# A change to a kernel

A Trainium2 kernel in Tile for eight cores. Each change is traced through the code before it is run; then its result is given, and at the end why.

## The inputs

From the reference program:

~~~python
kernel_name = 'mk_decoder_preln_d1_seqx_r4_f80cf7'
~~~

The reference program's inputs, by name, type and shape, before any split over the cores:

~~~text
x: bfloat16 [4, 512, 256]
ctx_1024: bfloat16 [4, 512, 256]
L0_attn_w_qkv: bfloat16 [256, 3072]
L0_attn_w_out: bfloat16 [1024, 256]
L0_ffn_w_router: bfloat16 [256, 8]
L0_ffn_w1: bfloat16 [8, 256, 512]
L0_ffn_w3: bfloat16 [8, 256, 512]
L0_ffn_w2: bfloat16 [8, 512, 256]
L0_ffn_sw1: bfloat16 [256, 512]
L0_ffn_sw3: bfloat16 [256, 512]
L0_ffn_sw2: bfloat16 [512, 256]
~~~

## The kernel

This version passes the check below.

~~~python
import numpy as np
import ml_dtypes
import concourse.bass as bass
import concourse.tile as tile
from concourse import mybir
from concourse.libnrt import PhysicalAddress, get_dma_mask_from_physical, logical_to_physical_core_id
from concourse.kernels.custom_comms.operand import DstId, remote_transfer
F32 = mybir.dt.float32
BF = mybir.dt.bfloat16
HF = mybir.dt.float16
ACTF = mybir.ActivationFunctionType
ALU = mybir.AluOpType
EPS = 1e-5
def input_shard_spec():
    b = ("core_a", "core_b")
    return {"x": (b, None, None), "ctx_1024": (b, None, None)}
def _consts():
    p = np.arange(128)[:, None]
    i = np.arange(64)[None, :]
    lo = p < 64
    q = np.where(lo, p, p - 64)
    b1 = np.where(lo, q <= i, q >= i + 1)
    b2 = np.where(lo, q >= i + 1, q <= i)
    mask = np.concatenate([b1, b2], axis=1).astype(np.float32)
    bf = np.concatenate([np.eye(128, dtype=np.float32), mask], axis=1).astype(ml_dtypes.bfloat16)
    f = np.zeros((128, 4), np.float32)
    f[:, 0] = ((np.arange(128) // 16) % 2 == 0)
    f[:, 1] = ((np.arange(128) // 16) % 2 == 1)
    f[:, 2] = -0.5
    f[:, 3] = 1.0
    vs = np.zeros((8, 64, 1), np.float32)
    vs[1::2] = 1.0
    return bf, f, vs
def kernel(tc, ins, outs):
    nc = tc.nc
    x, ctx = ins["x"], ins["ctx_1024"]
    wqkv, wout = ins["L0_attn_w_qkv"], ins["L0_attn_w_out"]
    wr = ins["L0_ffn_w_router"]
    w1, w3, w2 = ins["L0_ffn_w1"], ins["L0_ffn_w3"], ins["L0_ffn_w2"]
    sw1, sw3, sw2 = ins["L0_ffn_sw1"], ins["L0_ffn_sw3"], ins["L0_ffn_sw2"]
    out = outs[0]
    cb, cf, cv = _consts()
    cb_d, cf_d, cv_d = nc.inline_tensor(cb, name="cb"), nc.inline_tensor(cf, name="cf"), nc.inline_tensor(cv, name="cv")
    from contextlib import ExitStack
    with ExitStack() as es:
        W = es.enter_context(tc.sbuf_pool(name="W", bufs=1))
        P2 = es.enter_context(tc.sbuf_pool(name="P2", bufs=2))
        P3 = es.enter_context(tc.sbuf_pool(name="P3", bufs=4))
        PS = es.enter_context(tc.psum_pool(name="PS", bufs=6))
        PA = es.enter_context(tc.psum_pool(name="PA", bufs=2))
        def ps(shape, dt=F32):
            return PS.tile(shape, dt, tag="ps", name="ps")
        def pa(shape):
            return PA.tile(shape, F32, tag="pa", name="pa")
        pid = nc.sync.partition_id()
        par = pid & 1
        xo = W.tile([128, 2, 256], BF, name="xo")
        xh = W.tile([128, 256], BF, name="xh")
        nc.sync.dma_start(out=xo[:], in_=x[0, bass.ds(par * 256, 256), :].rearrange("(t p) d -> p t d", p=128))
        nc.sync.dma_start(out=xh[64:128, :], in_=x[0, bass.ds(par * 192, 64), :])
        cbt = W.tile([128, 256], BF, name="cbt")
        cft = W.tile([128, 4], F32, name="cft")
        vst = W.tile([128, 1], F32, name="vst")
        nc.gpsimd.dma_start(out=cbt[:], in_=cb_d[:, :])
        nc.gpsimd.dma_start(out=cft[:], in_=cf_d[:, :])
        nc.sync.dma_start(out=vst[64:128, :], in_=cv_d[bass.ds(pid, 1), :, :].rearrange("o p f -> (o p) f"))
        identh = W.tile([128, 128], HF, name='identh')
        nc.vector.tensor_copy(out=identh[:], in_=cbt[:, 0:128])
        ident, mask = cbt[:, 0:128], cbt[:, 128:256]
        wq = {}
        for i, (nm, c0) in enumerate((("q0", 0), ("k0", 1024), ("v0", 2048), ("q1", 512), ("k1", 1536), ("v1", 2560))):
            t_ = W.tile([128, 2, 512], BF, name="w" + nm)
            (nc.scalar if i < 3 else nc.sync).dma_start(
                out=t_[:], in_=wqkv[:, c0:c0 + 512].rearrange("(k p) n -> p k n", p=128))
            wq[nm] = t_
        ctxt = W.tile([128, 4, 256], BF, name="ctxt")
        nc.sync.dma_start(out=ctxt[:], in_=ctx[0, :, :].rearrange("(k p) d -> p k d", p=128))
        wo = W.tile([128, 8, 256], BF, name="wo")
        nc.sync.dma_start(out=wo[:], in_=wout[:, :].rearrange("(c p) n -> p c n", p=128))
        wrt = W.tile([128, 2, 8], BF, name="wrt")
        nc.sync.dma_start(out=wrt[:], in_=wr[:, :].rearrange("(k p) n -> p k n", p=128))
        ew = []
        for e in (8, 0, 1, 2, 3, 4, 5, 6, 7):
            a = W.tile([128, 2, 512], BF, name=f"w1_{e}")
            b = W.tile([128, 2, 512], BF, name=f"w3_{e}")
            c = W.tile([128, 4, 256], BF, name=f"w2_{e}")
            s1, s3, s2 = (sw1[:, :], sw3[:, :], sw2[:, :]) if e == 8 else (w1[e], w3[e], w2[e])
            nc.sync.dma_start(out=a[:], in_=s1.rearrange("(k p) n -> p k n", p=128))
            nc.sync.dma_start(out=b[:], in_=s3.rearrange("(k p) n -> p k n", p=128))
            nc.sync.dma_start(out=c[:], in_=s2.rearrange("(k p) n -> p k n", p=128))
            ew.append((e, a, b, c))
        def ln(src, n0, n1, dst):
            st = P3.tile([128, 6], F32, tag="st", name="st")
            mv = P3.tile([128, 2], F32, tag="mv", name="mv")
            rs = P3.tile([128, 1], F32, tag="rs", name="rs")
            s = slice(n0, n1)
            nc.vector.bn_stats(out=st[s], in_=src)
            nc.vector.bn_aggr(out=mv[s], in_=st[s])
            nc.vector.tensor_scalar_add(mv[s, 1:2], mv[s, 1:2], EPS)
            nc.gpsimd.tensor_tensor(out=rs[s], in0=mv[s, 1:2], in1=cft[s, 2:3], op=ALU.pow)
            nc.vector.tensor_scalar(out=dst, in0=src, scalar1=mv[s, 0:1], scalar2=rs[s], op0=ALU.subtract, op1=ALU.mult)
        flip = [0]
        def evac(dst, src):
            flip[0] ^= 1
            if flip[0]:
                nc.scalar.copy(out=dst, in_=src)
            else:
                nc.vector.tensor_copy(out=dst, in_=src)
        ctxp = W.tile([128, 4, 16, 17], BF, name="ctxp")
        nc.gpsimd.memset(ctxp[:, :, :, 16:17], 1.0)
        nc.gpsimd.tensor_copy(out=ctxp[:, :, :, 0:16], in_=ctxt[:].rearrange("p k (h d) -> p k h d", d=16))
        xn = W.tile([128, 3, 256], HF, name="xn")
        xT = W.tile([128, 2, 320], HF, name="xT")
        for i, (src, a, b) in enumerate(((xo[:, 0, :], 0, 128), (xh[64:128, :], 64, 128), (xo[:, 1, :], 0, 128))):
            ln(src, a, b, xn[a:b, i, :])
            tp = ps([128, 2, 128], HF)
            n = b - a
            for k in range(2):
                nc.tensor.transpose(tp[:, k, 0:n], xn[a:b, i, k * 128:(k + 1) * 128], identh[a:b, a:b])
            o = (64, 0, 192)[i]
            evac(xT[:, :, o:o + n], tp[:, :, 0:n])
        qT = W.tile([128, 8, 256], HF, name="qT")
        kT = W.tile([128, 8, 320], HF, name="kT")
        V = [W.tile([128, 16, 65], BF, name=f"V{t}") for t in range(2)]
        VA = [W.tile([128, 16, 65], BF, name=f"VA{t}") for t in range(2)]
        for t in range(2):
            nc.gpsimd.memset(V[t][:, :, 64:65], 1.0)
        def qk(g):
            for m2 in range(2):
                q_ps = ps([128, 2, 256])
                for j in range(2):
                    m = m2 * 2 + j
                    for k in range(2):
                        nc.tensor.matmul(q_ps[:, j, :], lhsT=wq[f"q{g}"][:, k, m * 128:(m + 1) * 128],
                                         rhs=xT[:, k, 64:320], start=(j == 0 and k == 0), stop=(k == 1), skip_group_check=True)
                evac(qT[:, g * 4 + m2 * 2:g * 4 + m2 * 2 + 2, :], q_ps[:])
            for m in range(4):
                k_ps = ps([128, 320])
                for k in range(2):
                    nc.tensor.matmul(k_ps[:], lhsT=wq[f"k{g}"][:, k, m * 128:(m + 1) * 128],
                                     rhs=xT[:, k, :], start=(k == 0), stop=(k == 1))
                evac(kT[:, g * 4 + m, :], k_ps[:])
        def vproj(g):
            hs = slice(g * 8, g * 8 + 8)
            for t in range(2):
                v_ps = ps([128, 8, 64])
                for k in range(2):
                    nc.tensor.matmul(v_ps[:], lhsT=xT[:, k, 64 + t * 128:192 + t * 128], rhs=wq[f"v{g}"][:, k, :],
                                     start=(k == 0), stop=(k == 1))
                evac(V[t][:, hs, 0:64], v_ps[:])
            h_ps = ps([128, 8, 64])
            for k in range(2):
                nc.tensor.matmul(h_ps[64:128], lhsT=xT[:, k, 0:64], rhs=wq[f"v{g}"][:, k, :],
                                 start=(k == 0), stop=(k == 1))
            nc.vector.tensor_scalar_mul(VA[0][64:128, hs, 0:64], h_ps[64:128], vst[64:128])
            nc.vector.tensor_copy(out=VA[0][64:128, hs, 64:65], in_=vst[64:128, None, :].to_broadcast([64, 8, 1]))
            nc.gpsimd.tensor_copy(out=VA[0][0:64, hs, :], in_=V[0][0:64, hs, :])
            nc.gpsimd.tensor_copy(out=VA[1][64:128, hs, :], in_=V[0][64:128, hs, :])
            nc.gpsimd.tensor_copy(out=VA[1][0:64, hs, :], in_=V[1][0:64, hs, :])
        ao = [W.tile([128, 16, 64], BF, name=f"ao{t}") for t in range(2)]
        def win(t, g):
            sE = ps([128, 4, 128])
            sO = ps([128, 4, 128])
            for idx in range(4):
                m = g * 4 + idx
                for pr, s_ in ((0, sE), (1, sO)):
                    r = slice(pr * 64, pr * 64 + 64)
                    qs = t * 128
                    ko = 64 * (2 * t)
                    nc.tensor.matmul(s_[0:64, idx, :], lhsT=kT[r, m, ko + 64:ko + 128], rhs=qT[r, m, qs:qs + 128],
                                     start=(idx == 0), stop=True, skip_group_check=True)
                    nc.tensor.matmul(s_[64:128, idx, 0:64], lhsT=kT[r, m, ko:ko + 64], rhs=qT[r, m, qs:qs + 64],
                                     start=(idx == 0), stop=True, skip_group_check=True)
                    nc.tensor.matmul(s_[64:128, idx, 64:128], lhsT=kT[r, m, ko + 128:ko + 192], rhs=qT[r, m, qs + 64:qs + 128],
                                     start=False, stop=True, skip_group_check=True)
            pt = P2.tile([128, 2, 4, 128], BF, tag="pw", name="pw")
            for pr, s_ in ((0, sE), (1, sO)):
                nc.scalar.activation(out=pt[:, pr], in_=s_[:], func=ACTF.Exp, scale=0.125)
            nc.vector.tensor_mul(out=pt[:], in0=pt[:], in1=mask[:, None, None, :].to_broadcast([128, 2, 4, 128]))
            for hh in range(2):
                o_ps = ps([128, 4, 65])
                first = [True, True]
                for i4 in range(4):
                    idx, pr = hh * 2 + i4 // 2, i4 % 2
                    h = g * 8 + 2 * idx + pr
                    for b, v_ in ((0, VA[t]), (1, V[t])):
                        nc.tensor.matmul(o_ps[b * 64:b * 64 + 64, i4, :], lhsT=pt[:, pr, idx, b * 64:b * 64 + 64],
                                         rhs=v_[:, h, :], start=first[b], stop=True, skip_group_check=True)
                        first[b] = False
                rc = P3.tile([128, 4, 1], F32, tag="rc", name="rc")
                nc.vector.reciprocal(out=rc[:], in_=o_ps[:, :, 64:65])
                h0 = g * 8 + hh * 4
                nc.vector.tensor_mul(out=ao[t][:, h0:h0 + 4, :], in0=o_ps[:, :, 0:64], in1=rc[:].to_broadcast([128, 4, 64]))
        x1 = [W.tile([128, 256], F32, name=f"x1_{t}") for t in range(2)]
        x2 = [W.tile([128, 256], F32, name=f"x2_{t}") for t in range(2)]
        q2T = [W.tile([128, 2, 128], HF, name=f"q2T{t}") for t in range(2)]
        xfT = [W.tile([128, 2, 128], HF, name=f"xfT{t}") for t in range(2)]
        def lnT(src, dst):
            n_ = P2.tile([128, 256], HF, tag="lnn", name="lnn")
            ln(src, 0, 128, n_[:])
            tp = ps([128, 2, 128], HF)
            for k in range(2):
                nc.tensor.transpose(tp[:, k, :], n_[:, k * 128:(k + 1) * 128], identh)
            evac(dst, tp[:])
        def outproj(t):
            aT = P2.tile([128, 8, 128], BF, tag="aT", name="aT")
            tp = ps([128, 8, 128], BF)
            aof = ao[t][:].rearrange("p h d -> p (h d)")
            for c in range(8):
                nc.tensor.transpose(tp[:, c, :], aof[:, c * 128:(c + 1) * 128], ident)
            evac(aT[:, 0:4], tp[:, 0:4])
            evac(aT[:, 4:8], tp[:, 4:8])
            y = ps([128, 256])
            for c in range(8):
                nc.tensor.matmul(y[:], lhsT=aT[:, c, :], rhs=wo[:, c, :], start=(c == 0), stop=(c == 7))
            nc.vector.tensor_add(out=x1[t][:], in0=xo[:, t, :], in1=y[:])
            lnT(x1[t][:], q2T[t][:])
        cT = [W.tile([128, 2, 512], BF, name=f"cT{i}") for i in range(2)]
        def ctxprep():
            for half in range(2):
                tp = ps([128, 4, 128], BF)
                for kt in range(4):
                    nc.tensor.transpose(tp[:, kt, :], ctxt[:, kt, half * 128:(half + 1) * 128], ident)
                nc.scalar.mul(out=cT[0][:, half, :], in_=tp[:].rearrange("p a b -> p (a b)"), mul=cft[:, 0:1])
                nc.vector.tensor_scalar_mul(cT[1][:, half, :], tp[:].rearrange("p a b -> p (a b)"), cft[:, 1:2])
        def xattn(t):
            o_ps = pa([128, 16, 17])
            first = True
            for kt in range(4):
                for r in range(4):
                    s_ = ps([128, 4, 128])
                    rs_ = slice(32 * r, 32 * r + 32)
                    for i4 in range(4):
                        half, pr = i4 // 2, i4 % 2
                        nc.tensor.matmul(s_[:, i4, :], lhsT=cT[pr][rs_, half, kt * 128:(kt + 1) * 128],
                                         rhs=q2T[t][rs_, half, :], start=(i4 == 0), stop=True, skip_group_check=True,
                                         tile_position=(32 * r, 0))
                    pt = P3.tile([128, 4, 128], BF, tag="px", name="px")
                    nc.scalar.activation(out=pt[:], in_=s_[:], func=ACTF.Exp, scale=0.25)
                    for i4 in range(4):
                        half, pr = i4 // 2, i4 % 2
                        h = half * 8 + 2 * r + pr
                        nc.tensor.matmul(o_ps[:, h, :], lhsT=pt[:, i4, :], rhs=ctxp[:, kt, h, :],
                                         start=first, stop=(kt == 3), skip_group_check=True)
                        first = False
            rc = P3.tile([128, 16, 1], F32, tag="rcx", name="rcx")
            nc.vector.reciprocal(out=rc[:], in_=o_ps[:, :, 16:17])
            ox = P2.tile([128, 16, 16], F32, tag="ox", name="ox")
            nc.vector.tensor_mul(out=ox[:], in0=o_ps[:, :, 0:16], in1=rc[:].to_broadcast([128, 16, 16]))
            nc.vector.tensor_add(out=x2[t][:], in0=x1[t][:], in1=ox[:].rearrange("p h d -> p (h d)"))
            lnT(x2[t][:], xfT[t][:])
        NEG = -3.0e38
        def router(t):
            l_ps = ps([128, 8])
            for k in range(2):
                nc.tensor.matmul(l_ps[:], lhsT=xfT[t][:, k, :], rhs=wrt[:, k, :], start=(k == 0), stop=(k == 1))
            l = P2.tile([128, 8], F32, tag="l", name="l")
            nc.vector.tensor_copy(out=l[:], in_=l_ps[:])
            mx = P2.tile([128, 8], F32, tag="mx", name="mx")
            nc.vector.max(out=mx[:], in_=l[:])
            nm = P2.tile([128, 1], F32, tag="nm", name="nm")
            nc.vector.tensor_scalar_mul(nm[:], mx[:, 0:1], -1.0)
            ex = P2.tile([128, 8], F32, tag="ex", name="ex")
            nc.scalar.activation(out=ex[:], in_=l[:], func=ACTF.Exp, bias=nm[:])
            mr = P2.tile([128, 8], F32, tag="mr", name="mr")
            nc.vector.memset(mx[:, 2:8], NEG)
            nc.vector.match_replace(out=mr[:], in_to_replace=mx[:], in_values=l[:], imm_value=NEG)
            sel = P2.tile([128, 8], F32, tag="sel", name="sel")
            nc.vector.tensor_tensor(out=sel[:], in0=l[:], in1=mr[:], op=ALU.not_equal)
            cw = P2.tile([128, 8], F32, tag="cw", name="cw")
            sm = P2.tile([128, 1], F32, tag="sm", name="sm")
            nc.vector.scalar_tensor_tensor(out=cw[:], in0=ex[:], scalar=0.5, in1=sel[:], op0=ALU.mult, op1=ALU.mult, accum_out=sm[:])
            nc.vector.tensor_scalar_mul(sm[:], sm[:], 2.0)
            nc.vector.reciprocal(out=sm[:], in_=sm[:])
            cwb = P2.tile([128, 8], BF, tag="cwb", name="cwb")
            nc.vector.tensor_scalar_mul(cwb[:], cw[:], sm[:])
            bc = P2.tile([128, 8, 128], BF, tag="bc", name="bc")
            for hh in range(2):
                b_ps = ps([128, 4, 128])
                for j in range(4):
                    e = hh * 4 + j
                    nc.tensor.matmul(b_ps[:, j, :], lhsT=cwb[:, e:e + 1].to_broadcast([128, 128]), rhs=ident,
                                     start=(j == 0), stop=True, skip_group_check=True)
                evac(bc[:, hh * 4:hh * 4 + 4, :], b_ps[:])
            return bc
        osb = W.tile([128, 2, 256], BF, name="osb")
        def moe(t):
            xh_ = P2.tile([128, 2, 128], BF, tag="xs", name="xs", bufs=4)
            nc.vector.tensor_scalar_mul(xh_[:], xfT[t][:], 0.5)
            y = pa([128, 256])
            bc = None
            first = True
            for e, a, b, c in ew:
                if e == 8:
                    xs = xh_
                else:
                    if bc is None:
                        bc = router(t)
                    xs = P2.tile([128, 2, 128], BF, tag="xs", name="xs", bufs=4)
                    nc.vector.tensor_mul(out=xs[:], in0=xfT[t][:], in1=bc[:, e, None, :].to_broadcast([128, 2, 128]))
                h1 = ps([128, 4, 128])
                h3 = ps([128, 4, 128])
                for m in range(4):
                    for k in range(2):
                        nc.tensor.matmul(h1[:, m, :], lhsT=a[:, k, m * 128:(m + 1) * 128], rhs=xfT[t][:, k, :],
                                         start=(m == 0 and k == 0), stop=(k == 1), skip_group_check=True)
                for m in range(4):
                    for k in range(2):
                        nc.tensor.matmul(h3[:, m, :], lhsT=b[:, k, m * 128:(m + 1) * 128], rhs=xs[:, k, :],
                                         start=(m == 0 and k == 0), stop=(k == 1), skip_group_check=True)
                th = P3.tile([128, 4, 128], BF, tag="th", name="th")
                nc.scalar.activation(out=th[:], in_=h1[:], func=ACTF.Tanh, scale=0.5)
                u = P3.tile([128, 4, 128], BF, tag="u", name="u")
                nc.vector.scalar_tensor_tensor(out=u[:], in0=th[:], scalar=1.0, in1=h1[:], op0=ALU.add, op1=ALU.mult)
                g = P3.tile([128, 4, 128], BF, tag="g", name="g")
                nc.vector.tensor_mul(out=g[:], in0=u[:], in1=h3[:])
                for m in range(4):
                    nc.tensor.matmul(y[:], lhsT=g[:, m, :], rhs=c[:, m, :], start=first, stop=(e == 7 and m == 3))
                    first = False
            nc.vector.tensor_add(out=osb[:, t, :], in0=x2[t][:], in1=y[:])
        qk(0)
        vproj(0)
        ctxprep()
        win(0, 0)
        qk(1)
        vproj(1)
        win(0, 1)
        outproj(0)
        win(1, 0)
        win(1, 1)
        outproj(1)
        xattn(0)
        xattn(1)
        moe(0)
        moe(1)
        gath = W.tile([128, 8, 512], BF, name="gath")
        of = out[:, :, :].rearrange("b (h t p) d -> p (b h) t d", h=2, t=2, p=128)
        nc.sync.dma_start(out=of[:, 0], in_=osb[:])
        groups = [list(range(8))]
        with tc.collective(replica_groups=groups, shared_outs=[gath[:]], sems=1) as cc:
            for arm in tc.SwitchCoreId([mybir.EngineType.Pool, mybir.EngineType.SP], n=512):
                rank = arm.logical % 8
                n4 = arm.node_id_4 if hasattr(arm, "node_id_4") else 0
                dst0 = logical_to_physical_core_id(arm.logical - rank, n4, trn_type="TRN2")
                if rank == 0:
                    cc.wait_entry_barrier(synchronizes=[gath[:]])
                    tot = 0
                    for r in range(1, 8):
                        ph = logical_to_physical_core_id(arm.logical - rank + r, n4, trn_type="TRN2")
                        tot += get_dma_mask_from_physical(ph, dst0).bit_count()
                    cc.wait_inc(cc.sems[0], tot, acquire=[gath[:]])
                    nc.sync.dma_start(out=of[:, 1:8], in_=gath[:, 1:8, :].rearrange("p r (t d) -> p r t d", t=2))
                else:
                    pa_ = PhysicalAddress.from_phys(dst0)
                    cc.remote_dma(gath[:, rank, :], osb[:].rearrange("p t d -> p (t d)"), remote_sem=cc.sems[0],
                                  pid=pa_.pnc, routing_id=pa_.rid,
                                  dma_engine_mask=get_dma_mask_from_physical(arm.pa.phys, dst0))
~~~

## The check

Each version is built for the chip and then run in the instruction-level simulator with its race detector on. The run must end, and the outputs must be finite and agree with the reference within bounds. A version can fail by a data race, a semaphore race, a deadlock, NaN or inf, wrong values, a read of memory that it has not written, or a refusal by the build. The simulator fills memory that was never written with NaN and refuses most reads of bytes that still belong to an earlier tile. Tile gives a tile its slot at its first write; tiles of one tag take their slots in the order in which the code first writes them, while other ready work may be reordered; a deadlock over slots is found when the kernel is built.

## Change 1, to the kernel above

~~~diff
--- before.py
+++ after.py
@@ -68,11 +68,16 @@
         nc.vector.tensor_copy(out=identh[:], in_=cbt[:, 0:128])
         ident, mask = cbt[:, 0:128], cbt[:, 128:256]
         wq = {}
-        for i, (nm, c0) in enumerate((("q0", 0), ("k0", 1024), ("v0", 2048), ("q1", 512), ("k1", 1536), ("v1", 2560))):
+        def wload(nm, c0, eng):
             t_ = W.tile([128, 2, 512], BF, name="w" + nm)
-            (nc.scalar if i < 3 else nc.sync).dma_start(
-                out=t_[:], in_=wqkv[:, c0:c0 + 512].rearrange("(k p) n -> p k n", p=128))
+            eng.dma_start(out=t_[:], in_=wqkv[:, c0:c0 + 512].rearrange("(k p) n -> p k n", p=128))
             wq[nm] = t_
+        wload("q0", 0, nc.scalar)
+        wload("k0", 1024, nc.scalar)
+        wload("v0", 2048, nc.sync)
+        wload("q1", 512, nc.sync)
+        wload("k1", 1536, nc.sync)
+        wload("v1", 2560, nc.sync)
         ctxt = W.tile([128, 4, 256], BF, name="ctxt")
         nc.sync.dma_start(out=ctxt[:], in_=ctx[0, :, :].rearrange("(k p) d -> p k d", p=128))
         wo = W.tile([128, 8, 256], BF, name="wo")
@@ -89,84 +94,95 @@
             nc.sync.dma_start(out=b[:], in_=s3.rearrange("(k p) n -> p k n", p=128))
             nc.sync.dma_start(out=c[:], in_=s2.rearrange("(k p) n -> p k n", p=128))
             ew.append((e, a, b, c))
-        def ln(src, n0, n1, dst):
+        def lnstat(src, s):
             st = P3.tile([128, 6], F32, tag="st", name="st")
             mv = P3.tile([128, 2], F32, tag="mv", name="mv")
             rs = P3.tile([128, 1], F32, tag="rs", name="rs")
-            s = slice(n0, n1)
             nc.vector.bn_stats(out=st[s], in_=src)
             nc.vector.bn_aggr(out=mv[s], in_=st[s])
             nc.vector.tensor_scalar_add(mv[s, 1:2], mv[s, 1:2], EPS)
             nc.gpsimd.tensor_tensor(out=rs[s], in0=mv[s, 1:2], in1=cft[s, 2:3], op=ALU.pow)
+            return mv, rs
+        def lnapply(src, s, mv, rs, dst):
             nc.vector.tensor_scalar(out=dst, in0=src, scalar1=mv[s, 0:1], scalar2=rs[s], op0=ALU.subtract, op1=ALU.mult)
-        flip = [0]
-        def evac(dst, src):
-            flip[0] ^= 1
-            if flip[0]:
+        def evac(eng, dst, src):
+            if eng == "a":
                 nc.scalar.copy(out=dst, in_=src)
             else:
                 nc.vector.tensor_copy(out=dst, in_=src)
+        wz = W.tile([128, 512], BF, name="wz")
+        nc.vector.memset(wz[:], 0.0)
+        wps = ps([128, 512])
+        for _ in range(12):
+            nc.tensor.matmul(wps[:], lhsT=wz[:, 0:128], rhs=wz[:], start=True, stop=True)
         ctxp = W.tile([128, 4, 16, 17], BF, name="ctxp")
+        V = [W.tile([128, 16, 65], BF, name=f"V{t}") for t in range(2)]
+        VA = [W.tile([128, 16, 65], BF, name=f"VA{t}") for t in range(2)]
+        for t in range(2):
+            nc.gpsimd.memset(V[t][:, :, 64:65], 1.0)
         nc.gpsimd.memset(ctxp[:, :, :, 16:17], 1.0)
-        nc.gpsimd.tensor_copy(out=ctxp[:, :, :, 0:16], in_=ctxt[:].rearrange("p k (h d) -> p k h d", d=16))
         xn = W.tile([128, 3, 256], HF, name="xn")
         xT = W.tile([128, 2, 320], HF, name="xT")
-        for i, (src, a, b) in enumerate(((xo[:, 0, :], 0, 128), (xh[64:128, :], 64, 128), (xo[:, 1, :], 0, 128))):
-            ln(src, a, b, xn[a:b, i, :])
+        parts = ((xo[:, 0, :], 0, 128), (xh[64:128, :], 64, 128), (xo[:, 1, :], 0, 128))
+        stats = [lnstat(src, slice(a, b)) for src, a, b in parts]
+        for i, (src, a, b) in enumerate(parts):
+            lnapply(src, slice(a, b), *stats[i], xn[a:b, i, :])
             tp = ps([128, 2, 128], HF)
             n = b - a
             for k in range(2):
                 nc.tensor.transpose(tp[:, k, 0:n], xn[a:b, i, k * 128:(k + 1) * 128], identh[a:b, a:b])
             o = (64, 0, 192)[i]
-            evac(xT[:, :, o:o + n], tp[:, :, 0:n])
+            evac("ada"[i], xT[:, :, o:o + n], tp[:, :, 0:n])
+        nc.vector.tensor_copy(out=VA[0][64:128, :, 64:65], in_=vst[64:128, None, :].to_broadcast([64, 16, 1]))
+        nc.gpsimd.tensor_copy(out=ctxp[:, :, :, 0:16], in_=ctxt[:].rearrange("p k (h d) -> p k h d", d=16))
         qT = W.tile([128, 8, 256], HF, name="qT")
         kT = W.tile([128, 8, 320], HF, name="kT")
-        V = [W.tile([128, 16, 65], BF, name=f"V{t}") for t in range(2)]
-        VA = [W.tile([128, 16, 65], BF, name=f"VA{t}") for t in range(2)]
-        for t in range(2):
-            nc.gpsimd.memset(V[t][:, :, 64:65], 1.0)
-        def qk(g):
-            for m2 in range(2):
-                q_ps = ps([128, 2, 256])
-                for j in range(2):
-                    m = m2 * 2 + j
-                    for k in range(2):
-                        nc.tensor.matmul(q_ps[:, j, :], lhsT=wq[f"q{g}"][:, k, m * 128:(m + 1) * 128],
-                                         rhs=xT[:, k, 64:320], start=(j == 0 and k == 0), stop=(k == 1), skip_group_check=True)
-                evac(qT[:, g * 4 + m2 * 2:g * 4 + m2 * 2 + 2, :], q_ps[:])
-            for m in range(4):
-                k_ps = ps([128, 320])
+        def proj(dst, w, g, c0, c1, ms, eng):
+            n = c1 - c0
+            p_ = ps([128, len(ms), n])
+            for j, m in enumerate(ms):
                 for k in range(2):
-                    nc.tensor.matmul(k_ps[:], lhsT=wq[f"k{g}"][:, k, m * 128:(m + 1) * 128],
-                                     rhs=xT[:, k, :], start=(k == 0), stop=(k == 1))
-                evac(kT[:, g * 4 + m, :], k_ps[:])
-        def vproj(g):
+                    nc.tensor.matmul(p_[:, j, :], lhsT=w[:, k, m * 128:(m + 1) * 128], rhs=xT[:, k, c0:c1],
+                                     start=(j == 0 and k == 0), stop=(k == 1), skip_group_check=True)
+            return p_
+        def Q(g, t, eng):
+            p_ = proj(qT, wq[f"q{g}"], g, 64 + t * 128, 192 + t * 128, range(4), eng)
+            evac(eng, qT[:, g * 4:g * 4 + 4, t * 128:t * 128 + 128], p_[:])
+        def K(g, t, eng):
+            if t == 0:
+                for i in range(2):
+                    p_ = proj(kT, wq[f"k{g}"], g, 0, 192, (2 * i, 2 * i + 1), eng)
+                    evac("ad"[i] if eng == "x" else eng, kT[:, g * 4 + 2 * i:g * 4 + 2 * i + 2, 0:192], p_[:])
+            else:
+                p_ = proj(kT, wq[f"k{g}"], g, 192, 320, range(4), eng)
+                evac(eng, kT[:, g * 4:g * 4 + 4, 192:320], p_[:])
+        def Vp(g, t, eng):
             hs = slice(g * 8, g * 8 + 8)
-            for t in range(2):
-                v_ps = ps([128, 8, 64])
+            v_ps = ps([128, 8, 64])
+            for k in range(2):
+                nc.tensor.matmul(v_ps[:], lhsT=xT[:, k, 64 + t * 128:192 + t * 128], rhs=wq[f"v{g}"][:, k, :],
+                                 start=(k == 0), stop=(k == 1))
+            evac(eng, V[t][:, hs, 0:64], v_ps[:])
+            if t == 0:
+                h_ps = ps([128, 8, 64])
                 for k in range(2):
-                    nc.tensor.matmul(v_ps[:], lhsT=xT[:, k, 64 + t * 128:192 + t * 128], rhs=wq[f"v{g}"][:, k, :],
+                    nc.tensor.matmul(h_ps[64:128], lhsT=xT[:, k, 0:64], rhs=wq[f"v{g}"][:, k, :],
                                      start=(k == 0), stop=(k == 1))
-                evac(V[t][:, hs, 0:64], v_ps[:])
-            h_ps = ps([128, 8, 64])
-            for k in range(2):
-                nc.tensor.matmul(h_ps[64:128], lhsT=xT[:, k, 0:64], rhs=wq[f"v{g}"][:, k, :],
-                                 start=(k == 0), stop=(k == 1))
-            nc.vector.tensor_scalar_mul(VA[0][64:128, hs, 0:64], h_ps[64:128], vst[64:128])
-            nc.vector.tensor_copy(out=VA[0][64:128, hs, 64:65], in_=vst[64:128, None, :].to_broadcast([64, 8, 1]))
-            nc.gpsimd.tensor_copy(out=VA[0][0:64, hs, :], in_=V[0][0:64, hs, :])
-            nc.gpsimd.tensor_copy(out=VA[1][64:128, hs, :], in_=V[0][64:128, hs, :])
-            nc.gpsimd.tensor_copy(out=VA[1][0:64, hs, :], in_=V[1][0:64, hs, :])
+                nc.vector.tensor_scalar_mul(VA[0][64:128, hs, 0:64], h_ps[64:128], vst[64:128])
+                nc.gpsimd.tensor_copy(out=VA[0][0:64, hs, :], in_=V[0][0:64, hs, :])
+                nc.gpsimd.tensor_copy(out=VA[1][64:128, hs, :], in_=V[0][64:128, hs, :])
+            else:
+                nc.gpsimd.tensor_copy(out=VA[1][0:64, hs, :], in_=V[1][0:64, hs, :])
         ao = [W.tile([128, 16, 64], BF, name=f"ao{t}") for t in range(2)]
-        def win(t, g):
+        pts = {}
+        def winS(t, g):
             sE = ps([128, 4, 128])
             sO = ps([128, 4, 128])
+            qs, ko = t * 128, 128 * t
             for idx in range(4):
                 m = g * 4 + idx
                 for pr, s_ in ((0, sE), (1, sO)):
                     r = slice(pr * 64, pr * 64 + 64)
-                    qs = t * 128
-                    ko = 64 * (2 * t)
                     nc.tensor.matmul(s_[0:64, idx, :], lhsT=kT[r, m, ko + 64:ko + 128], rhs=qT[r, m, qs:qs + 128],
                                      start=(idx == 0), stop=True, skip_group_check=True)
                     nc.tensor.matmul(s_[64:128, idx, 0:64], lhsT=kT[r, m, ko:ko + 64], rhs=qT[r, m, qs:qs + 64],
@@ -177,6 +193,9 @@
             for pr, s_ in ((0, sE), (1, sO)):
                 nc.scalar.activation(out=pt[:, pr], in_=s_[:], func=ACTF.Exp, scale=0.125)
             nc.vector.tensor_mul(out=pt[:], in0=pt[:], in1=mask[:, None, None, :].to_broadcast([128, 2, 4, 128]))
+            pts[t, g] = pt
+        def winPV(t, g):
+            pt = pts[t, g]
             for hh in range(2):
                 o_ps = ps([128, 4, 65])
                 first = [True, True]
@@ -195,26 +214,36 @@
         x2 = [W.tile([128, 256], F32, name=f"x2_{t}") for t in range(2)]
         q2T = [W.tile([128, 2, 128], HF, name=f"q2T{t}") for t in range(2)]
         xfT = [W.tile([128, 2, 128], HF, name=f"xfT{t}") for t in range(2)]
-        def lnT(src, dst):
+        lnn = {}
+        def lnA(src, key):
             n_ = P2.tile([128, 256], HF, tag="lnn", name="lnn")
-            ln(src, 0, 128, n_[:])
+            s = slice(0, 128)
+            lnapply(src, s, *lnstat(src, s), n_[:])
+            lnn[key] = n_
+        def lnB(key, dst, eng):
+            n_ = lnn[key]
             tp = ps([128, 2, 128], HF)
             for k in range(2):
                 nc.tensor.transpose(tp[:, k, :], n_[:, k * 128:(k + 1) * 128], identh)
-            evac(dst, tp[:])
-        def outproj(t):
+            evac(eng, dst, tp[:])
+        aTs = {}
+        def outT(t, engs):
             aT = P2.tile([128, 8, 128], BF, tag="aT", name="aT")
-            tp = ps([128, 8, 128], BF)
             aof = ao[t][:].rearrange("p h d -> p (h d)")
-            for c in range(8):
-                nc.tensor.transpose(tp[:, c, :], aof[:, c * 128:(c + 1) * 128], ident)
-            evac(aT[:, 0:4], tp[:, 0:4])
-            evac(aT[:, 4:8], tp[:, 4:8])
+            for hf in range(2):
+                tp = ps([128, 4, 128], BF)
+                for c in range(4):
+                    cc_ = hf * 4 + c
+                    nc.tensor.transpose(tp[:, c, :], aof[:, cc_ * 128:(cc_ + 1) * 128], ident)
+                evac(engs[hf], aT[:, hf * 4:hf * 4 + 4], tp[:])
+            aTs[t] = aT
+        def outP(t):
+            aT = aTs[t]
             y = ps([128, 256])
             for c in range(8):
                 nc.tensor.matmul(y[:], lhsT=aT[:, c, :], rhs=wo[:, c, :], start=(c == 0), stop=(c == 7))
             nc.vector.tensor_add(out=x1[t][:], in0=xo[:, t, :], in1=y[:])
-            lnT(x1[t][:], q2T[t][:])
+            lnA(x1[t][:], ("q", t))
         cT = [W.tile([128, 2, 512], BF, name=f"cT{i}") for i in range(2)]
         def ctxprep():
             for half in range(2):
@@ -223,34 +252,53 @@
                     nc.tensor.transpose(tp[:, kt, :], ctxt[:, kt, half * 128:(half + 1) * 128], ident)
                 nc.scalar.mul(out=cT[0][:, half, :], in_=tp[:].rearrange("p a b -> p (a b)"), mul=cft[:, 0:1])
                 nc.vector.tensor_scalar_mul(cT[1][:, half, :], tp[:].rearrange("p a b -> p (a b)"), cft[:, 1:2])
-        def xattn(t):
-            o_ps = pa([128, 16, 17])
-            first = True
-            for kt in range(4):
-                for r in range(4):
-                    s_ = ps([128, 4, 128])
+        xo_ps = {}
+        def xS(t, u):
+            kt, rp = u // 2, u % 2
+            ss = [ps([128, 4, 128]) for _ in range(2)]
+            for i4 in range(4):
+                half, pr = i4 // 2, i4 % 2
+                for j in range(2):
+                    r = rp * 2 + j
                     rs_ = slice(32 * r, 32 * r + 32)
-                    for i4 in range(4):
-                        half, pr = i4 // 2, i4 % 2
-                        nc.tensor.matmul(s_[:, i4, :], lhsT=cT[pr][rs_, half, kt * 128:(kt + 1) * 128],
-                                         rhs=q2T[t][rs_, half, :], start=(i4 == 0), stop=True, skip_group_check=True,
-                                         tile_position=(32 * r, 0))
-                    pt = P3.tile([128, 4, 128], BF, tag="px", name="px")
-                    nc.scalar.activation(out=pt[:], in_=s_[:], func=ACTF.Exp, scale=0.25)
-                    for i4 in range(4):
-                        half, pr = i4 // 2, i4 % 2
-                        h = half * 8 + 2 * r + pr
-                        nc.tensor.matmul(o_ps[:, h, :], lhsT=pt[:, i4, :], rhs=ctxp[:, kt, h, :],
-                                         start=first, stop=(kt == 3), skip_group_check=True)
-                        first = False
+                    nc.tensor.matmul(ss[j][:, i4, :], lhsT=cT[pr][rs_, half, kt * 128:(kt + 1) * 128],
+                                     rhs=q2T[t][rs_, half, :], start=(i4 == 0), stop=True, skip_group_check=True,
+                                     tile_position=(32 * r, 0))
+            pt = P3.tile([128, 2, 4, 128], BF, tag="px", name="px")
+            for j in range(2):
+                nc.scalar.activation(out=pt[:, j], in_=ss[j][:], func=ACTF.Exp, scale=0.25)
+            pts["x", t, u] = pt
+        def xPV(t, u):
+            kt, rp = u // 2, u % 2
+            if u == 0:
+                xo_ps[t] = pa([128, 16, 17])
+            o_ps, pt = xo_ps[t], pts["x", t, u]
+            for j in range(2):
+                for i4 in range(4):
+                    half, pr = i4 // 2, i4 % 2
+                    h = half * 8 + 2 * (rp * 2 + j) + pr
+                    nc.tensor.matmul(o_ps[:, h, :], lhsT=pt[:, j, i4, :], rhs=ctxp[:, kt, h, :],
+                                     start=(u == 0 and j == 0 and i4 == 0), stop=(kt == 3), skip_group_check=True)
+        def xEnd(t):
+            o_ps = xo_ps[t]
             rc = P3.tile([128, 16, 1], F32, tag="rcx", name="rcx")
             nc.vector.reciprocal(out=rc[:], in_=o_ps[:, :, 16:17])
             ox = P2.tile([128, 16, 16], F32, tag="ox", name="ox")
             nc.vector.tensor_mul(out=ox[:], in0=o_ps[:, :, 0:16], in1=rc[:].to_broadcast([128, 16, 16]))
             nc.vector.tensor_add(out=x2[t][:], in0=x1[t][:], in1=ox[:].rearrange("p h d -> p (h d)"))
-            lnT(x2[t][:], xfT[t][:])
+            lnA(x2[t][:], ("f", t))
+        def xattn(t):
+            for u in range(8):
+                xS(t, u)
+                yield
+                if u:
+                    xPV(t, u - 1)
+            yield
+            xPV(t, 7)
+            xEnd(t)
         NEG = -3.0e38
-        def router(t):
+        bcs = {}
+        def routerA(t):
             l_ps = ps([128, 8])
             for k in range(2):
                 nc.tensor.matmul(l_ps[:], lhsT=xfT[t][:, k, :], rhs=wrt[:, k, :], start=(k == 0), stop=(k == 1))
@@ -269,11 +317,13 @@
             nc.vector.tensor_tensor(out=sel[:], in0=l[:], in1=mr[:], op=ALU.not_equal)
             cw = P2.tile([128, 8], F32, tag="cw", name="cw")
             sm = P2.tile([128, 1], F32, tag="sm", name="sm")
-            nc.vector.scalar_tensor_tensor(out=cw[:], in0=ex[:], scalar=0.5, in1=sel[:], op0=ALU.mult, op1=ALU.mult, accum_out=sm[:])
-            nc.vector.tensor_scalar_mul(sm[:], sm[:], 2.0)
+            nc.vector.scalar_tensor_tensor(out=cw[:], in0=ex[:], scalar=2.0, in1=sel[:], op0=ALU.mult, op1=ALU.mult, accum_out=sm[:])
             nc.vector.reciprocal(out=sm[:], in_=sm[:])
             cwb = P2.tile([128, 8], BF, tag="cwb", name="cwb")
-            nc.vector.tensor_scalar_mul(cwb[:], cw[:], sm[:])
+            nc.vector.tensor_scalar(out=cwb[:], in0=cw[:], scalar1=sm[:], scalar2=0.5, op0=ALU.mult, op1=ALU.mult)
+            bcs["cwb", t] = cwb
+        def routerB(t):
+            cwb = bcs["cwb", t]
             bc = P2.tile([128, 8, 128], BF, tag="bc", name="bc")
             for hh in range(2):
                 b_ps = ps([128, 4, 128])
@@ -281,58 +331,98 @@
                     e = hh * 4 + j
                     nc.tensor.matmul(b_ps[:, j, :], lhsT=cwb[:, e:e + 1].to_broadcast([128, 128]), rhs=ident,
                                      start=(j == 0), stop=True, skip_group_check=True)
-                evac(bc[:, hh * 4:hh * 4 + 4, :], b_ps[:])
-            return bc
+                evac("ad"[hh], bc[:, hh * 4:hh * 4 + 4, :], b_ps[:])
+            bcs[t] = bc
         osb = W.tile([128, 2, 256], BF, name="osb")
+        def expert(t, i):
+            e, a, b, c = ew[i]
+            xs = P2.tile([128, 2, 128], BF, tag="xs", name="xs", bufs=4)
+            if e == 8:
+                nc.vector.tensor_scalar_mul(xs[:], xfT[t][:], 0.5)
+            else:
+                nc.vector.tensor_mul(out=xs[:], in0=xfT[t][:], in1=bcs[t][:, e, None, :].to_broadcast([128, 2, 128]))
+            h1 = ps([128, 4, 128])
+            h3 = ps([128, 4, 128])
+            for m in range(4):
+                for k in range(2):
+                    nc.tensor.matmul(h1[:, m, :], lhsT=a[:, k, m * 128:(m + 1) * 128], rhs=xfT[t][:, k, :],
+                                     start=(m == 0 and k == 0), stop=(k == 1), skip_group_check=True)
+            for m in range(4):
+                for k in range(2):
+                    nc.tensor.matmul(h3[:, m, :], lhsT=b[:, k, m * 128:(m + 1) * 128], rhs=xs[:, k, :],
+                                     start=(m == 0 and k == 0), stop=(k == 1), skip_group_check=True)
+            th = P3.tile([128, 4, 128], BF, tag="th", name="th")
+            nc.scalar.activation(out=th[:], in_=h1[:], func=ACTF.Tanh, scale=0.5)
+            u = P3.tile([128, 4, 128], BF, tag="u", name="u")
+            nc.vector.scalar_tensor_tensor(out=u[:], in0=th[:], scalar=1.0, in1=h1[:], op0=ALU.add, op1=ALU.mult)
+            g = P3.tile([128, 4, 128], BF, tag="g", name="g")
+            nc.vector.tensor_mul(out=g[:], in0=u[:], in1=h3[:])
+            bcs["g", t, i] = g
+        ys = {}
+        def down(t, i):
+            c, g = ew[i][3], bcs["g", t, i]
+            if i == 0:
+                ys[t] = pa([128, 256])
+            for m in range(4):
+                nc.tensor.matmul(ys[t][:], lhsT=g[:, m, :], rhs=c[:, m, :], start=(i == 0 and m == 0), stop=(i == 8 and m == 3))
         def moe(t):
-            xh_ = P2.tile([128, 2, 128], BF, tag="xs", name="xs", bufs=4)
-            nc.vector.tensor_scalar_mul(xh_[:], xfT[t][:], 0.5)
-            y = pa([128, 256])
-            bc = None
-            first = True
-            for e, a, b, c in ew:
-                if e == 8:
-                    xs = xh_
-                else:
-                    if bc is None:
-                        bc = router(t)
-                    xs = P2.tile([128, 2, 128], BF, tag="xs", name="xs", bufs=4)
-                    nc.vector.tensor_mul(out=xs[:], in0=xfT[t][:], in1=bc[:, e, None, :].to_broadcast([128, 2, 128]))
-                h1 = ps([128, 4, 128])
-                h3 = ps([128, 4, 128])
-                for m in range(4):
-                    for k in range(2):
-                        nc.tensor.matmul(h1[:, m, :], lhsT=a[:, k, m * 128:(m + 1) * 128], rhs=xfT[t][:, k, :],
-                                         start=(m == 0 and k == 0), stop=(k == 1), skip_group_check=True)
-                for m in range(4):
-                    for k in range(2):
-                        nc.tensor.matmul(h3[:, m, :], lhsT=b[:, k, m * 128:(m + 1) * 128], rhs=xs[:, k, :],
-                                         start=(m == 0 and k == 0), stop=(k == 1), skip_group_check=True)
-                th = P3.tile([128, 4, 128], BF, tag="th", name="th")
-                nc.scalar.activation(out=th[:], in_=h1[:], func=ACTF.Tanh, scale=0.5)
-                u = P3.tile([128, 4, 128], BF, tag="u", name="u")
-                nc.vector.scalar_tensor_tensor(out=u[:], in0=th[:], scalar=1.0, in1=h1[:], op0=ALU.add, op1=ALU.mult)
-                g = P3.tile([128, 4, 128], BF, tag="g", name="g")
-                nc.vector.tensor_mul(out=g[:], in0=u[:], in1=h3[:])
-                for m in range(4):
-                    nc.tensor.matmul(y[:], lhsT=g[:, m, :], rhs=c[:, m, :], start=first, stop=(e == 7 and m == 3))
-                    first = False
-            nc.vector.tensor_add(out=osb[:, t, :], in0=x2[t][:], in1=y[:])
-        qk(0)
-        vproj(0)
+            routerA(t)
+            expert(t, 0)
+            yield
+            routerB(t)
+            for i in range(1, 9):
+                expert(t, i)
+                down(t, i - 1)
+                yield
+            down(t, 8)
+            nc.vector.tensor_add(out=osb[:, t, :], in0=x2[t][:], in1=ys[t][:])
+        def step(g_, n=1):
+            for _ in range(n):
+                if next(g_, "end") == "end":
+                    return
+        Q(0, 0, "d"); K(0, 0, "x")
+        winS(0, 0)
+        Vp(0, 0, "a")
+        Q(1, 0, "a"); K(1, 0, "x")
+        winS(0, 1)
+        Vp(1, 0, "a")
+        winPV(0, 0)
         ctxprep()
-        win(0, 0)
-        qk(1)
-        vproj(1)
-        win(0, 1)
-        outproj(0)
-        win(1, 0)
-        win(1, 1)
-        outproj(1)
-        xattn(0)
-        xattn(1)
-        moe(0)
-        moe(1)
+        Q(0, 1, "d"); K(0, 1, "d")
+        winPV(0, 1)
+        winS(1, 0)
+        Vp(0, 1, "d")
+        outT(0, "ad")
+        Q(1, 1, "d"); K(1, 1, "d")
+        outP(0)
+        Vp(1, 1, "d")
+        winPV(1, 0)
+        winS(1, 1)
+        lnB(("q", 0), q2T[0][:], "a")
+        xa0 = xattn(0)
+        step(xa0, 2)
+        winPV(1, 1)
+        step(xa0, 2)
+        outT(1, "dd")
+        step(xa0, 1)
+        outP(1)
+        step(xa0, 2)
+        lnB(("q", 1), q2T[1][:], "d")
+        step(xa0, 10)
+        xa1 = xattn(1)
+        step(xa1, 3)
+        lnB(("f", 0), xfT[0][:], "d")
+        m0 = moe(0)
+        for _ in range(6):
+            step(m0)
+            step(xa1)
+        step(xa1, 10)
+        step(m0, 2)
+        lnB(("f", 1), xfT[1][:], "d")
+        m1 = moe(1)
+        step(m1)
+        step(m0, 10)
+        step(m1, 20)
         gath = W.tile([128, 8, 512], BF, name="gath")
         of = out[:, :, :].rearrange("b (h t p) d -> p (b h) t d", h=2, t=2, p=128)
         nc.sync.dma_start(out=of[:, 0], in_=osb[:])
~~~

### Trace

1. Hunks, in order.
 - Weights: `wload` puts q0 and k0 on `nc.scalar`, the other four on `nc.sync`.
 - `ln` is split into `lnstat`/`lnapply`. `evac` gets an engine argument. `wz` and the tile `wps` (tag ps) with 12 matmuls are added. The `V`/`VA` tiles and the V memsets move up, and the ctxp copy moves down.
 - Three stats run ahead of three applies (tags st, mv, rs). The column `VA[0][64:128, :, 64:65]` is written once.
 - `proj`, `Q`, `K` and `Vp` work per query tile t, on ps shapes [128,4,128] and [128,2,192].
 - `win` becomes `winS`/`winPV`, with tag pw held between them. lnT becomes `lnA`/`lnB` (tag lnn). outproj becomes `outT`/`outP`.
 - `xattn` becomes a generator with paired row tiles; px is [128,2,4,128].
 - The router scaling is changed and split into `routerA`/`routerB`. moe becomes a generator over `expert`/`down`. The main schedule is new.

2. Weights. Does each `wq[...]` exist under the name read? `wload` stores `wq[nm]` for q0, k0, v0, q1, k1, v1, with offsets 0, 1024, 2048, 512, 1536, 2560. These are the old pairs. The W pool's tiles have distinct names, so nothing aliases.

3. Warm-up. `nc.vector.memset(wz[:], 0.0)` writes all 512 columns before `lhsT=wz[:, 0:128], rhs=wz[:]` reads them. The output is 512 fp32 = 2048 B, one bank. Could `wps` hold its slot for ever, having no reader? Its release depends on its accessors, which are the 12 matmuls; after them the slot is free. Later ps tiles begin with start or a transpose, so stale zeros are not added.

4. Layer norm split. `lnstat` allocates st, mv, rs; three calls precede the applies and the tags have 4 slots, so nothing waits on a later apply. `*stats[i]` supplies mv, rs in the order `lnapply(src, s, mv, rs, dst)`. For i=1, s=64:128 is used on mv, rs, cft and xn alike. The xT pieces go to 64:192, 0:64 and 192:320, covering all 320 columns.

5. Projections. Q: `ps([128, 4, 128])` is 2048 B, one bank; K(g,0): 2·192·4 = 1536 B; K(g,1): 2048 B. Only j=0,k=0 has start. That start clears the bank's bits, so each j>0 overwrites at k=0 and adds at k=1; the Trainium skill's PSUM page allows this for disjoint columns. K's pieces write kT columns 0:192 for m pairs (0,1),(2,3) and then 192:320 for four. With eng "x" and t=0, `"ad"[i]` selects the engine; t=1 is only called with "d". All names resolve.

6. Do the window reads stay inside what is written? winS(0,g): ko=0 reads kT 0:192 and qT 0:128, written by K(g,0) and Q(g,0). winS(1,g): ko=128 reads 128:320, needing K(g,1) and Q(g,1). Schedule: K(0,1) precedes winS(1,0), and K(1,1) precedes winS(1,1). The old `64 * (2 * t)` equals 128·t.

7. V and VA. For winPV(0,g): VA[0][0:64] is copied from V[0] with the ones column; VA[0][64:128, hs, 0:64] comes from h_ps·vst, and column 64 for all 16 heads from the single vst copy. For winPV(1,g): VA[1][64:128] comes from V[0][64:128] in Vp(g,0), and VA[1][0:64] from V[1] in Vp(g,1). Order: Vp(0,0), Vp(1,0) precede winPV(0,0), winPV(0,1); Vp(0,1) precedes winPV(1,0); Vp(1,1) precedes winPV(1,1). No byte is read unwritten. GpSimd reads only SBUF here (V, VA, ctxt, mv, cft).

8. Tag pw, 2 slots. Writes: (0,0), (0,1), (1,0), (1,1). winPV(0,0) stands before winS(1,0), and winPV(0,1) before winS(1,1). Each release depends only on earlier code, so no cycle arises.

9. Output projection. outT(0) follows winPV(0,0) and winPV(0,1), so ao[0] is complete; outT(1) follows winPV(1,1). tp is [128,4,128] BF, and the two halves fill aT chunks 0..3 and 4..7. `lnn` entries are written q0, q1, f0, f1, and each lnB precedes the next lnA except where two slots suffice.

10. Generator for xattn(0). `step` tests `next(g_, "end") == "end"`; a yield gives None. Step 2: xS0; xS1. Step 2: xPV0,xS2; xPV1,xS3. Step 1: xPV2,xS4. Step 2: xPV3,xS5; xPV4,xS6. Step 10: xPV5,xS7; xPV6; xPV7,xEnd, end. q2T[0] is written by lnB(q,0) before the first trip. px: at most two tiles open, 4 slots. Units u=0..7 cover kt=0..3 and r pairs (0,1),(2,3), so all 16 heads are met for each kt.

11. Do the alternating row tiles share a bank? `ss[j]` are two tiles and r=rp·2+j; j=0 and j=1 write different PSUM tiles, thus different banks. The PSUM page's collision between row tiles needs one bank, so this does not apply. The later xPV into o_ps is a full-height matmul into its own bank. Its start is only at u=0,j=0,i4=0; the other 15 heads' columns find clear bits and overwrite at kt=0, then accumulate.

12. xattn(1): 3 + 6 nexts, with the tenth inside step(xa1,10) reaching xPV7 and xEnd(1). lnB(f,1) comes after it. lnB(f,0) comes after xEnd(0). q2T[1] is written before xa1 begins.

13. Tag pa, 2 slots. First writes: xo0, xo1 (second trip of xa1), ys0 (second trip of m0), ys1 (second trip of m1). ys0 needs xo0, last read in xEnd(0), earlier. ys1 needs xo1, read in xEnd(1), earlier; m1's first trip has no `down`. No inversion.

14. moe. m0 takes 6+2 nexts: expert7 and down6 are done. Then expert(1,0) writes g; m0 finishes expert8, down7, down8, tensor_add. Live g: (0,7), (1,0), (0,8), three of 4 slots. xs is used inside expert. bcs[t] is set by routerB before expert 1. `down` has start at i=0,m=0 and stop at i=8; the order of ew puts e=8 at i=0, with 0.5 scaling.

15. Tag ps, 6 slots. Every ps tile is evacuated inside its own function; the most open at once are two (winS, xS, expert). No function retains one, so program order satisfies all waits.

16. Router scaling. Old: cw=0.5·ex·sel, sm=0.5S·2=S, giving 0.5·ex·sel/S. New: cw=2·ex·sel, sm=2S, then 2·ex·sel/(2S)·0.5 = 0.5·ex·sel/S. `scalar1=sm[:]` is fp32 [128,1] and scalar2 is an immediate. Equal values.

17. SBUF. Growth is wz at 1024 B and px by 4·1024 B. The W tiles come to about 113 KiB, far below the limit. The tail with gath is untouched, and osb is complete before it is read.

18. Weighing. No fault was met. The riskiest access is the interleaved row-tile writes in xS, closed by `ss = [ps([128, 4, 128]) for _ in range(2)]`; next is the long-held pa tile, closed by xEnd preceding each reuse. The forecast is a pass.

Verdict before the run: it passes the check (chance of passing: 91 in 100).

### Result

The version passed the check.

## Why change 1 passed

A near version was refused by the build:

~~~text
AssertionError: tensor_scalar on nc.gpsimd: op0=add and op1=pow must each be one of bypass, add, subtract, mult, max, min, is_equal, is_gt, is_ge, is_le, is_lt, the Pool engine's TENSOR_SCALAR op set (neuron-cc: NCC_IXCG966 "Instruction engine check failed (Pool)"; a bit-vector op pair is a Vector-engine-only form there, NCC_IBIR766). not_equal and the bit-vector ops run on nc.vector.tensor_scalar; divide, pow, mod and abs_max on neither engine's tensor_scalar
~~~

From that version to this one:

~~~diff
--- before.py
+++ after.py
@@ -101,5 +101,6 @@
             nc.vector.bn_stats(out=st[s], in_=src)
             nc.vector.bn_aggr(out=mv[s], in_=st[s])
-            nc.gpsimd.tensor_scalar(out=rs[s], in0=mv[s, 1:2], scalar1=EPS, scalar2=-0.5, op0=ALU.add, op1=ALU.pow)
+            nc.vector.tensor_scalar_add(mv[s, 1:2], mv[s, 1:2], EPS)
+            nc.gpsimd.tensor_tensor(out=rs[s], in0=mv[s, 1:2], in1=cft[s, 2:3], op=ALU.pow)
             return mv, rs
         def lnapply(src, s, mv, rs, dst):
~~~

The easiest place to break is the inverse square root in `lnstat`. The near version did it in one instruction, `nc.gpsimd.tensor_scalar(... op0=ALU.add, op1=ALU.pow)`, and the build refused it. The rule comes from the message, not from a skill page: on `nc.gpsimd`, each op of a `tensor_scalar` must be in a printed list that holds `add` but not `pow`. The message adds that `pow` is on neither engine's `tensor_scalar`, so moving that instruction to `nc.vector` would not help.

This version splits it. `nc.vector.tensor_scalar_add(mv[s, 1:2], mv[s, 1:2], EPS)` adds EPS, and `nc.gpsimd.tensor_tensor(out=rs[s], in0=mv[s, 1:2], in1=cft[s, 2:3], op=ALU.pow)` raises to the power held as data, `f[:, 2] = -0.5`. The passing kernel's `ln` has the same pair; the change only moves it into `lnstat`. All operands are SBUF tiles, so the PSUM page's ban on GpSimd does not arise.

A second risk is the pairing of row tiles in `xS`. The PSUM page says two TensorE writes from different row tiles of one tiling mode into one bank and 32-partition quadrant at the same time collide. `ss = [ps([128, 4, 128]) for _ in range(2)]` gives each row tile its own tile of 2048 B, a whole bank. No near run tests that line.

On a chip. No chip run of this version is shown, and a pass in the simulator leaves that open.

The trace in hindsight. The forecast was right. Steps 5, 7, 11 and 13 to 16 carry it, but no step tests `op=ALU.pow` against the engine's op set; step 4 follows only slots and slices.

Step 1, "on ps shapes [128,4,128] and [128,2,192]": that fits `Q` and `K`; the two ps tiles in `Vp` are `[128, 8, 64]`, also one bank each.

Step 7, "GpSimd reads only SBUF here (V, VA, ctxt, mv, cft)": GpSimd writes VA and does not read it; the conclusion stands.

Step 13, "xo1 (second trip of xa1)": `xPV(t, 0)` runs when the generator resumes for u=1's successor, so the first write is in the third trip. The slot order still holds.

Step 15, "Every ps tile is evacuated inside its own function": `wps` has no reader, and `proj` returns `p_` to its caller.

Step 17, "about 113 KiB": with `gath` (8192 B) and `wz` the W tiles sum to 123,188 B, about 120 KiB, still far below the limit.

The pass settles that the build accepts the two-instruction form.

To carry over. When a layer-norm helper on GpSimd is split or fused, check each ALU op against the op set of that instruction form on that engine: here `pow` is accepted in `tensor_tensor` and refused in `tensor_scalar`.
